# A change to a kernel

A Trainium2 kernel in raw Bass for eight cores. Each change is traced through the code before it is run; then its result is given, and at the end why.

## The inputs

From the reference program:

~~~python
kernel_name = 'mk_seq_postln_d1_jaxref_2048_e02376'
def setup_inputs(seed: int = 0):
    np.random.seed(seed)
    _w = jnp.asarray
    def _L0_attn_setup():
        import jax, jax.numpy as jnp
        import numpy as np
        D_MODEL = 2048
        NUM_HEADS = 16
        HEAD_DIM = D_MODEL // NUM_HEADS
        LAYER_IDX = 0
        NUM_LAYERS = 13
        REINIT_LAMBDA = 0.8
        def _heads(t, B, S):
            return t.reshape(B, S, NUM_HEADS, HEAD_DIM).transpose(0, 2, 1, 3)
        key = jax.random.key(seed)
        ks = jax.random.split(key, 8)
        B, S = (2, 2048)
        x = jax.random.normal(ks[0], (B, S, D_MODEL), dtype=jnp.float32)
        init = 1.0 / np.sqrt(D_MODEL)
        def w(k):
            return jax.random.uniform(k, (D_MODEL, D_MODEL), dtype=jnp.float32, minval=-init, maxval=init)
        lam_init = REINIT_LAMBDA * ((LAYER_IDX + 1) / NUM_LAYERS)
        return {'x': x, 'q1_w': w(ks[1]), 'k1_w': w(ks[2]), 'q2_w': w(ks[3]), 'k2_w': w(ks[4]), 'v_w': w(ks[5]), 'o_w': w(ks[6]), 'lambda_param': jnp.full((NUM_HEADS,), lam_init, dtype=jnp.float32)}
    _L0_attn_in = _L0_attn_setup()
    def _L0_ffn_setup():
        import jax, jax.numpy as jnp
        import numpy as np
        EPS = 1e-07
        def per_token_quant_int8(x, eps=EPS):
            absmax = jnp.max(jnp.abs(x), axis=-1, keepdims=True)
            scale = jnp.maximum(absmax, eps) / 127.0
            q = jnp.clip(jnp.round(x / scale), -128, 127).astype(jnp.int8)
            return (q, scale)
        key = jax.random.key(seed)
        k1, k2, k3, k4 = jax.random.split(key, 4)
        B, S, IN, OUT = (4, 4096, 2048, 2048)
        x = jax.random.normal(k1, (B, S, IN), dtype=jnp.float32)
        weight = jax.random.randint(k2, (OUT, IN), -127, 128, dtype=jnp.int32).astype(jnp.int8)
        w_scale = jax.random.uniform(k3, (OUT, 1), dtype=jnp.float32) * 0.01 + 0.0001
        bias = jax.random.normal(k4, (OUT,), dtype=jnp.float32)
        return {'x': x, 'weight': weight, 'w_scale': w_scale, 'bias': bias}
    _L0_ffn_in = _L0_ffn_setup()
    _d = {
        "L0_attn_x": _L0_attn_in["x"],
        "L0_attn_q1_w": _L0_attn_in["q1_w"],
        "L0_attn_k1_w": _L0_attn_in["k1_w"],
        "L0_attn_q2_w": _L0_attn_in["q2_w"],
        "L0_attn_k2_w": _L0_attn_in["k2_w"],
        "L0_attn_v_w": _L0_attn_in["v_w"],
        "L0_attn_o_w": _L0_attn_in["o_w"],
        "L0_attn_lambda_param": _L0_attn_in["lambda_param"],
        "L0_ffn_weight": _L0_ffn_in["weight"],
        "L0_ffn_w_scale": _L0_ffn_in["w_scale"],
        "L0_ffn_bias": _L0_ffn_in["bias"],
    }
    _x0 = _d["L0_attn_x"]
    _d["L0_attn_x"] = jax.random.normal(jax.random.fold_in(jax.random.key(seed), 1), (8, 2048, 2048), dtype=_x0.dtype)
    del _x0
    return _d
~~~

## The kernel

This version passes the check below.

~~~python
from contextlib import ExitStack
import numpy as np
import concourse.bass as bass
import concourse.mybir as mybir
from concourse.bass_utils import run_bass_kernel_spmd
F32 = mybir.dt.float32
BF16 = mybir.dt.bfloat16
F16 = mybir.dt.float16
I8 = mybir.dt.int8
AX = mybir.AxisListType.X
OP = mybir.AluOpType
AF = mybir.ActivationFunctionType
D = 2048
S = 2048
H = 16
NC_ = 16
NT = 16
NB = 4
NM = 5
GPH = NB * NM
NSTEP = H * NT
WSLOTS = 7
PVLAG = 8
NPC = 4
PCH = NC_ // NPC
NPRE = 3
HC = H - 1
FILL = (3, 12, 9, 0, 3, 12, 12, 12, 3, 12, 12, 12, 3, 12, 12, 12)
TB_MAJOR = (0, H - 1)
INV_SQRT_HD = 1.0 / np.sqrt(128.0)
MAGIC = 12582912.0
LN_EPS = 1e-5
Q_EPS = 1e-7
INV_D = 1.0 / 2048.0
INV127 = 1.0 / 127.0
def group_of(h, grp):
    if h in TB_MAJOR:
        return grp // NM, grp % NM
    return grp % NB, grp // NB
def group_at(h, tb, m):
    return GPH * h + (tb * NM + m if h in TB_MAJOR else m * NB + tb)
def fill_units():
    units, g = [], 0
    for i in range(NPRE):
        for qr in range(4):
            units.append([(i, qr, g, c) for c in range(HC if i == 0 else H)])
            g += 1
    for a, b, n in ((0, 1, 12), (4, 5, HC)):
        units[a], units[b] = units[a][:n] + units[b][:n], units[a][n:] + units[b][n:]
    return [u for grp in units for u in grp]
FUNITS = fill_units()
NFG = 4 * NPRE
FREST = sum(FILL)
FMID = (FREST + len(FUNITS)) // 2
def first_moment(i):
    return i + 1 if i <= NPRE else 2 * i - 1
def first_col(i):
    return 4 if 1 <= i < NPRE else 0
def last_moment(i):
    return i + 5 if i < 2 else min(2 * i + 4, i + NT + 1)
def fill_span(qt):
    return sum(FILL[:qt]), sum(FILL[:qt + 1])
def fill_groups(lo, hi):
    return [u[2] for u in FUNITS[lo:hi] if u[3] == (HC if u[0] == 0 else H) - 1]
def build_program():
    nc = bass.Bass("TRN2", target_bir_lowering=False)
    xt_d = nc.dram_tensor("xT", [NB, 128, NC_ * 512], F32, kind="ExternalInput").ap()
    x_d = nc.dram_tensor("x", [NT, 4, 128, 512], F32, kind="ExternalInput").ap()
    w_d = nc.dram_tensor("wqkv", [H * NM, NPC, 128, PCH * 128], F32, kind="ExternalInput").ap()
    wo_d = nc.dram_tensor("wo", [NC_, 4, 128, 512], F32, kind="ExternalInput").ap()
    wf_d = nc.dram_tensor("wffn", [NC_, 4, 128, 512], I8, kind="ExternalInput").ap()
    wob_d = nc.dram_tensor("wob", [NC_, 4, 128, 512], BF16).ap()
    wsb_d = nc.dram_tensor("wsb", [128, D], F32, kind="ExternalInput").ap()
    bb_d = nc.dram_tensor("bb", [128, D], F32, kind="ExternalInput").ap()
    lam_d = nc.dram_tensor("lam", [128, H], F32, kind="ExternalInput").ap()
    out_d = nc.dram_tensor("out", [S, D], F32, kind="ExternalOutput").ap()
    osc_d = nc.dram_tensor("osc", [NT, 128, HC * 128], BF16).ap()
    with ExitStack() as top:
        E = top.enter_context
        def sems(*names):
            return [E(nc.semaphore(n)) for n in names]
        sLAM, = sems("sLAM")
        sX = [sems(*[f"sX{tb}{p}" for p in range(NPC)]) for tb in range(NB)]
        sW = sems(*[f"sW{i}" for i in range(WSLOTS)])
        sPJ, sEV, sS, sEXP, sST, sD, sPV, sOE, sVT = sems(
            "sPJ", "sEV", "sS", "sEXP", "sST", "sD", "sPV", "sOE", "sVT")
        sDT = sems("sDT0", "sDT1", "sDT2", "sDT3")
        sOW = sems("sOW0", "sOW1")
        sWC, = sems("sWC")
        sWO = sems("sWO0", "sWO1", "sWO2", "sWO3")
        sWF = sems("sWF0", "sWF1", "sWF2", "sWF3")
        sCB, sOC0, sOC1 = sems("sCB", "sOC0", "sOC1")
        sOC = [sOC0, sOC1]
        sPU, sPX, sOF0, sOF1 = sems("sPU", "sPX", "sOF0", "sOF1")
        sOF = [sOF0, sOF1]
        sXI = sems("sXI0", "sXI1", "sXI2", "sXI3")
        sXJ = sems("sXJ0", "sXJ1", "sXJ2", "sXJ3")
        sOS = sems("sOS0", "sOS1", "sOS2", "sOS3")
        sTQ = sems("sTQ0", "sTQ1")
        sA, sF, sZ, sSQ, sQ, sZ2, sVC, sNF, sNL, sNE, sVAR, sSD, sRN, sGC, sFE = sems(
            "sA", "sF", "sZ", "sSQ", "sQ", "sZ2", "sVC", "sNF", "sNL", "sNE", "sVAR", "sSD", "sRN", "sGC", "sFE")
        scale_all = E(nc.sbuf_tensor("scale_all", [128, NT], F32))
        o15 = E(nc.sbuf_tensor("o15", [128, S], BF16))
        xw = E(nc.sbuf_tensor("xw", [128, NC_ * S], BF16))
        psS = [E(nc.psum_tensor("psS0", [128, 1024], F32)), E(nc.psum_tensor("psS1", [128, 1024], F32))]
        psP = E(nc.psum_tensor("psP", [128, 1024], F32))
        psO = E(nc.psum_tensor("psO", [128, 1024], F32))
        blk = E(nc.Block())
        with ExitStack() as pc:
            C = pc.enter_context
            xr1 = C(nc.sbuf_tensor("xr1", [128, D], F32))
            oc1 = C(nc.sbuf_tensor("oc1", [128, HC * 128], BF16))
            st = C(nc.sbuf_tensor("st", [128, 24], F32))
            stp = C(nc.sbuf_tensor("stp", [128, 4 * NPRE], F32))
            mv = C(nc.sbuf_tensor("mv", [128, 4], F32))
            lv = C(nc.sbuf_tensor("lv", [128, 16], F32))
            xr0 = C(nc.sbuf_tensor("xr0", [128, D], F32))
            xr = [xr0, xr1, C(nc.sbuf_tensor("xr2", [128, D], F32))]
            wfa = C(nc.sbuf_tensor("wfa", [128, 4 * D], BF16))
            oc = [C(nc.sbuf_tensor("oc0", [128, HC * 128], BF16)), oc1]
            wfb = C(nc.sbuf_tensor("wfb", [128, (NC_ - 4) * D], BF16))
            xr.append(C(nc.sbuf_tensor("xr3", [128, D], F32)))
            wsb = C(nc.sbuf_tensor("wsb_sb", [128, D], F32))
            bb = C(nc.sbuf_tensor("bb_sb", [128, D], F32))
            qb = C(nc.sbuf_tensor("qb", [128, D], BF16))
            tf = C(nc.sbuf_tensor("tf", [128, 1024], F32))
            qt_ = [C(nc.sbuf_tensor("qT0", [128, NC_, 128], BF16))]
            f16 = C(nc.sbuf_tensor("f16", [128, 1024], F16))
            qt_.append(C(nc.sbuf_tensor("qT1", [128, NC_, 128], BF16)))
            dump = C(nc.sbuf_tensor("dump", [128, 1024], BF16))
        with ExitStack() as pa:
            A = pa.enter_context
            wr = A(nc.sbuf_tensor("wr", [128, WSLOTS * 2048], BF16))
            qk = [A(nc.sbuf_tensor("qk0", [128, 4 * S], BF16))]
            vt = A(nc.sbuf_tensor("vt", [128, 2 * S], BF16))
            vv = [A(nc.sbuf_tensor("vv0", [128, NT, 128], BF16))]
            p1 = A(nc.sbuf_tensor("p1", [128, 4 * S], BF16))
            p2 = A(nc.sbuf_tensor("p2", [128, 3 * S], BF16))
            dt = [A(nc.sbuf_tensor("dt0", [128, NT, 512], BF16)), A(nc.sbuf_tensor("dt1", [128, NT, 512], BF16))]
            qk.append(A(nc.sbuf_tensor("qk1", [128, 4 * S], BF16)))
            vv.append(A(nc.sbuf_tensor("vv1", [128, NT, 128], BF16)))
            ot = A(nc.sbuf_tensor("ot", [128, 1024], BF16))
            lam_sb = A(nc.sbuf_tensor("lam_sb", [128, H], F32))
            neglam = A(nc.sbuf_tensor("neglam", [128, H], F32))
            acc = A(nc.sbuf_tensor("acc", [128, 16], F32))
            ss = A(nc.sbuf_tensor("ss", [128, 4], F32))
            rr = A(nc.sbuf_tensor("rr", [128, 4], F32))
            gg = A(nc.sbuf_tensor("gg", [128, 2], F32))
            def add_fill(ve, g):
                i, qr = g // 4, g % 4
                ve.wait_ge(sPU, g + 1)
                if qr == 0:
                    ve.wait_ge(sXI[i], 16)
                z = xr[i][:, qr * 512:(qr + 1) * 512]
                ve.scalar_tensor_tensor(z, psP[:, (g % 2) * 512:(g % 2) * 512 + 512], 1.0, z, OP.mult, OP.add,
                                        accum_out=stp[:, g:g + 1]).then_inc(sPX, 1)
            banks = [psP[:, 0:512], psP[:, 512:1024], psO[:, 0:512], psO[:, 512:1024],
                     psS[0][:, 0:512], psS[0][:, 512:1024], psS[1][:, 0:512], psS[1][:, 512:1024]]
            def vturned(h):
                return 16 * (NB + h)
            def wcount(i):
                return 16 * (i // WSLOTS + (0 if i % WSLOTS < NM else 1))
            def wf_at(c, lo, hi):
                return wfa[:, c * D + lo:c * D + hi] if c < 4 else wfb[:, (c - 4) * D + lo:(c - 4) * D + hi]
            def dest(h, tb, m):
                if m == 0:
                    return vt[:, (h % 2) * S + tb * 512:(h % 2) * S + (tb + 1) * 512]
                return qk[h % 2][:, (m - 1) * S + tb * 512:(m - 1) * S + (tb + 1) * 512]
            @blk.gpsimd
            def _(g):
                def wload(i):
                    g.dma_start(
                        out=wr[:, (i % WSLOTS) * 2048:(i % WSLOTS + 1) * 2048].rearrange("p (q t) -> p q t", q=NPC),
                        in_=w_d[i].rearrange("q p t -> p q t")).then_inc(sW[i % WSLOTS], 16)
                def xpiece(tb, p):
                    w = PCH * 512
                    g.dma_start(out=xw[:, tb * 8192 + p * w:tb * 8192 + (p + 1) * w],
                                in_=xt_d[tb][:, p * w:(p + 1) * w]).then_inc(sX[tb][p], 16)
                def wpiece(i, p):
                    w = PCH * 128
                    g.dma_start(out=wr[:, i * 2048 + p * w:i * 2048 + (p + 1) * w],
                                in_=w_d[i, p]).then_inc(sX[0][p], 16)
                for n in range(NB * NPC):
                    tb, p = n // NPC, n % NPC
                    if tb >= 1:
                        ob, op = (n - 3) // NPC, (n - 3) % NPC
                        g.wait_ge(sX[ob][op], 16 * (NM + 1) if ob == 0 else 16)
                    xpiece(tb, p)
                    if tb == 0:
                        for i in range(NM):
                            wpiece(i, p)
                wload(5)
                wload(6)
                for i in range(WSLOTS, H * NM):
                    old = i - WSLOTS
                    freed = group_at(old // NM, NB - 1, old % NM) + 1
                    g.wait_ge(sPJ, max(freed, GPH + 2 * old) if old < 2 * WSLOTS else freed)
                    if wcount(i) > 16:
                        g.wait_ge(sW[i % WSLOTS], wcount(i) - 16)
                    wload(i)
                    if i % 4 == 0 and i >= 16:
                        g.dma_start(out=wob_d[i // 4 - 4], in_=wo_d[i // 4 - 4]).then_inc(sWC, 16)
            @blk.sync
            def _(sy):
                sy.dma_start(out=lam_sb[:], in_=lam_d).then_inc(sLAM, 16)
                def vtrans(h, tb, n):
                    sy.wait_ge(sEV, group_at(h, tb + n - 1, 0) + 1)
                    if tb == 0:
                        if h >= 2:
                            sy.wait_ge(sPV, NB * (h - 1))
                        if h >= 1:
                            sy.wait_ge(sVT, vturned(h - 1))
                    sy.dma_start_transpose(out=vv[h % 2][:, 4 * tb:4 * (tb + n), :],
                                           in_=vt[:, (h % 2) * S + tb * 512:(h % 2) * S + (tb + n) * 512]
                                           ).then_inc(sVT, 16)
                def dtrans(s):
                    b, j = s // 4, s % 4
                    sy.wait_ge(sD, s + 1)
                    if b >= 1:
                        sy.wait_ge(sDT[j], 16 * b)
                    if b >= 2:
                        sy.wait_ge(sPV, b - 1)
                    sy.dma_start_transpose(
                        out=dt[b % 2][:, :, j * 128:(j + 1) * 128],
                        in_=p1[:, j * S:(j + 1) * S]).then_inc(sDT[j], 16)
                def owrite(b):
                    h, qb = b // 4, b % 4
                    sy.wait_ge(sOE, b + 1)
                    if b >= 2:
                        sy.wait_ge(sOW[b % 2], 16 * (b // 2))
                    sy.dma_start(
                        out=osc_d[qb * 4:qb * 4 + 4, :, h * 128:(h + 1) * 128].rearrange("j p t -> p j t"),
                        in_=ot[:, (b % 2) * 512:(b % 2) * 512 + 512].rearrange("p (j t) -> p j t", j=4),
                    ).then_inc(sOW[b % 2], 16)
                def vstep(h):
                    return max((group_at(h, NB - 1, 0) - GPH * h + 1) * NC_ // 20, PVLAG - 3)
                for tb in range(NB):
                    vtrans(0, tb, 1)
                for s in range(NSTEP):
                    dtrans(s)
                    if s // NT + 1 < H and s % NT == vstep(s // NT + 1):
                        vtrans(s // NT + 1, 0, NB)
                    if s % 4 == 3 and s >= PVLAG + 1 and (s - PVLAG - 1) // 4 < NB * HC:
                        owrite((s - PVLAG - 1) // 4)
            @blk.tensor
            def _(te):
                def proj_first(tb, p, m):
                    g = tb * NM + m
                    if m == 0:
                        if tb == 0 and p == 0:
                            te.wait_ge(sX[0][1], 16 * (NM + 1))
                        te.wait_ge(sX[tb][p], 16 * (NM + 1) if tb == 0 else 16)
                    if p == 0 and g >= 8:
                        te.wait_ge(sEV, g - 7)
                    for c in range(p * PCH, (p + 1) * PCH):
                        mm = te.matmul(banks[g % 8], wr[:, m * 2048 + c * 128:m * 2048 + (c + 1) * 128],
                                       xw[:, tb * 8192 + c * 512:tb * 8192 + (c + 1) * 512],
                                       start=(c == 0), stop=(c == NC_ - 1))
                    if p == NPC - 1:
                        mm.then_inc(sPJ, 1)
                def proj(h, u):
                    grp, c = u // NC_, u % NC_
                    tb, m = group_of(h, grp)
                    g, i = GPH * h + grp, NM * h + m
                    if c == 0:
                        if tb == 0:
                            te.wait_ge(sW[i % WSLOTS], wcount(i))
                        te.wait_ge(sEV, max(g - 1, GPH))
                    mm = te.matmul(
                        psP[:, (g % 2) * 512:(g % 2) * 512 + 512],
                        wr[:, (i % WSLOTS) * 2048 + c * 128:(i % WSLOTS) * 2048 + (c + 1) * 128],
                        xw[:, tb * 8192 + c * 512:tb * 8192 + (c + 1) * 512],
                        start=(c == 0), stop=(c == NC_ - 1))
                    if c == NC_ - 1:
                        mm.then_inc(sPJ, 1)
                def score(s, j):
                    h, qt = s // NT, s % NT
                    a, half = j // 2, j % 2
                    k = 4 * s + j
                    if qt == 0:
                        te.wait_ge(sEV, group_at(h, NB - 1, 2 * a + 2) + 1)
                    if k >= 2:
                        te.wait_ge(sEXP, k - 1)
                    q = qk[h % 2][:, 2 * a * S + qt * 128:2 * a * S + (qt + 1) * 128]
                    for n in range(2):
                        k0 = (2 * a + 1) * S + half * 1024 + n * 512
                        mm = te.matmul(psS[k % 2][:, n * 512:(n + 1) * 512], q,
                                       qk[h % 2][:, k0:k0 + 512], start=True, stop=True)
                    mm.then_inc(sS, 1)
                def pv(b, kt):
                    h = b // 4
                    if kt == 0:
                        for j in range(4):
                            te.wait_ge(sDT[j], 16 * (b + 1))
                        te.wait_ge(sVT, vturned(h))
                        if b >= 2:
                            te.wait_ge(sOE, b - 1)
                    mm = te.matmul(psO[:, (b % 2) * 512:(b % 2) * 512 + 512],
                                   vv[h % 2][:, kt, :], dt[b % 2][:, kt, :],
                                   start=(kt == 0), stop=(kt == NT - 1))
                    if kt == NT - 1:
                        mm.then_inc(sPV, 1)
                for tb in range(NB):
                    for p in range(NPC):
                        for m in range(NM):
                            proj_first(tb, p, m)
                def fill(n):
                    i, qr, g, c = FUNITS[n]
                    if c == 0:
                        if g % 4 == 0:
                            te.wait_ge(sOF[i % 2], 16 * (i // 2 + 1))
                        te.wait_ge(sEV, GPH * H)
                        if g >= 2:
                            te.wait_ge(sPX, g - 1)
                    if g == 0 and c % 4 == 0:
                        te.wait_ge(sWO[c // 4], 64)
                    if c == HC:
                        te.wait_ge(sOE, NB * HC + 1)
                        lhs = o15[:, i * 128:(i + 1) * 128]
                    else:
                        lhs = oc[i % 2][:, c * 128:(c + 1) * 128]
                    last = c == (HC if i == 0 else H) - 1
                    mm = te.matmul(psP[:, (g % 2) * 512:(g % 2) * 512 + 512], lhs,
                                   xw[:, c * D + qr * 512:c * D + (qr + 1) * 512], start=(c == 0), stop=last)
                    if last:
                        mm.then_inc(sPU, 1)
                for s in range(NSTEP):
                    h, qt = s // NT, s % NT
                    for j in range(4):
                        score(s, j)
                        if h + 1 < H:
                            for u in range(qt * 20 + j * 5, qt * 20 + j * 5 + 5):
                                proj(h + 1, u)
                        else:
                            u0, u1 = fill_span(qt)
                            for u in range(u0 + (u1 - u0) * j // 4, u0 + (u1 - u0) * (j + 1) // 4):
                                fill(u)
                        if s >= PVLAG and (s - PVLAG) % 4 == 0:
                            for kt in range(4 * j, 4 * j + 4):
                                pv((s - PVLAG) // 4, kt)
                for kt in range(NT):
                    pv(NB * H - 2, kt)
                for u in range(FREST, FMID):
                    fill(u)
                for half in range(2):
                    te.wait_ge(sEXP, 4 * NSTEP - 1 + half)
                    te.wait_ge(sOE, NB * HC + 1)
                    for n in range(2):
                        mm = te.matmul(psS[half][:, n * 512:(n + 1) * 512], o15[:, 0:128],
                                       xw[:, HC * D + half * 1024 + n * 512:HC * D + half * 1024 + (n + 1) * 512],
                                       start=True, stop=True)
                    mm.then_inc(sA, 1)
                for u in range(FMID, len(FUNITS)):
                    fill(u)
                for kt in range(NT):
                    pv(NB * H - 1, kt)
            @blk.scalar
            def _(sc):
                def oevac(b):
                    sc.wait_ge(sPV, b + 1)
                    if 2 <= b < NB * HC:
                        sc.wait_ge(sOW[b % 2], 16 * (b // 2))
                    sc.copy(ot[:, (b % 2) * 512:(b % 2) * 512 + 512] if b < NB * HC
                            else o15[:, (b % NB) * 512:(b % NB) * 512 + 512],
                            psO[:, (b % 2) * 512:(b % 2) * 512 + 512]).then_inc(sOE, 1)
                for s in range(NSTEP):
                    for j in range(4):
                        k = 4 * s + j
                        a, half = j // 2, j % 2
                        if j == 0 and s >= 4:
                            sc.wait_ge(sDT[s % 4], 16 * (s // 4))
                        if j == 2 and s >= 3:
                            sc.wait_ge(sD, s - 2)
                        sc.wait_ge(sS, k + 1)
                        base = (s % 4) * S if a == 0 else (s % 3) * S
                        out = (p1 if a == 0 else p2)[:, base + half * 1024:base + half * 1024 + 1024]
                        sc.activation(out, psS[k % 2][:], AF.Exp, scale=INV_SQRT_HD,
                                      accum_out=acc[:, (s % 4) * 4 + j:(s % 4) * 4 + j + 1]).then_inc(sEXP, 1)
                        if j == 1 and s >= PVLAG + 1 and (s - PVLAG - 1) % 4 == 0:
                            oevac((s - PVLAG - 1) // 4)
            @blk.vector
            def _(ve):
                def evac(g):
                    h, grp = g // GPH, g % GPH
                    tb, m = group_of(h, grp)
                    ve.wait_ge(sPJ, g + 1)
                    if tb == 0 and m == 0 and h >= 2:
                        ve.wait_ge(sVT, vturned(h - 2))
                    src = banks[g % 8] if h == 0 else psP[:, (g % 2) * 512:(g % 2) * 512 + 512]
                    ve.tensor_copy(dest(h, tb, m), src).then_inc(sEV, 1)
                def combine(s):
                    h, r = s // NT, s % 2
                    a4 = (s % 4) * 4
                    pa_, pb_ = p1[:, (s % 4) * S:(s % 4 + 1) * S], p2[:, (s % 3) * S:(s % 3 + 1) * S]
                    ve.wait_ge(sEXP, 4 * s + 4)
                    ve.tensor_tensor(ss[:, 2 * r:2 * r + 2], acc[:, a4:a4 + 4:2], acc[:, a4 + 1:a4 + 4:2],
                                     OP.add).then_inc(sST, 1)
                    ve.wait_ge(sST, 4 * s + 1)
                    ve.reciprocal(rr[:, 2 * r:2 * r + 2], ss[:, 2 * r:2 * r + 2]).then_inc(sST, 1)
                    ve.wait_ge(sST, 4 * s + 2)
                    ve.tensor_scalar(gg[:, r:r + 1], rr[:, 2 * r + 1:2 * r + 2], neglam[:, h:h + 1], None,
                                     OP.mult).then_inc(sST, 1)
                    ve.tensor_scalar(pa_, pa_, rr[:, 2 * r:2 * r + 1], None, OP.mult).then_inc(sST, 1)
                    ve.wait_ge(sST, 4 * s + 4)
                    ve.scalar_tensor_tensor(pa_, pb_, gg[:, r:r + 1], pa_, OP.mult, OP.add).then_inc(sD, 1)
                ve.wait_ge(sLAM, 16)
                ve.tensor_scalar(neglam[:], lam_sb[:], -1.0, None, OP.mult)
                for g in range(GPH):
                    evac(g)
                for s in range(NSTEP):
                    h, qt = s // NT, s % NT
                    if s >= 1:
                        combine(s - 1)
                    if h + 1 < H:
                        for grp in range(qt * 20 // NC_, (qt + 1) * 20 // NC_):
                            evac(GPH * (h + 1) + grp)
                    else:
                        for g in fill_groups(*fill_span(qt)):
                            add_fill(ve, g)
                combine(NSTEP - 1)
                for g in fill_groups(FREST, FMID):
                    add_fill(ve, g)
        def moments(e, tick, n, scol, col, late=0):
            e.wait_ge(sSQ, 2 * n)
            m, x2 = mv[:, 0:1], mv[:, 1:2]
            var, r0, t = (lv[:, col + j:col + j + 1] for j in range(3))
            r, nb = lv[:, col + 4:col + 5], lv[:, col + 5:col + 6]
            tick(e.tensor_tensor(mv[:, 2:4], st[:, scol:scol + 2], st[:, scol + 2:scol + 4], OP.add))
            tick(e.tensor_scalar(mv[:, 0:2], mv[:, 2:4], INV_D, None, OP.mult))
            tick(e.tensor_tensor(t, m, m, OP.mult))
            tick(e.tensor_tensor(t, x2, t, OP.subtract))
            if late:
                e.tensor_scalar(var, t, LN_EPS, None, OP.add).then_inc(sVAR, 1)
                e.wait_ge(sSD, late)
                tick(e.reciprocal(r0, lv[:, col + 3:col + 4]))
            else:
                tick(e.tensor_scalar(var, t, LN_EPS, None, OP.add))
                tick(e.tensor_tensor(r0, var, lv[:, 15:16], OP.pow))
            tick(e.tensor_tensor(t, r0, r0, OP.mult))
            tick(e.tensor_tensor(t, t, var, OP.mult))
            tick(e.tensor_scalar(t, t, -0.5, 1.5, OP.mult, OP.add))
            tick(e.tensor_tensor(r, r0, t, OP.mult))
            tick(e.tensor_tensor(t, m, r, OP.mult))
            e.tensor_scalar(nb, t, -1.0, None, OP.mult).then_inc(sRN, 1)
        psA = psS
        psF = [[psP, psO], psS]
        @blk.gpsimd
        def _(g):
            def woload(c):
                g.wait_ge(sPJ, group_at(H - 1, c // 4, NM - 1) + 1)
                g.dma_start(out=xw[:, c * D:(c + 1) * D].rearrange("p (q t) -> p q t", q=4),
                            in_=wob_d[c].rearrange("q p t -> p q t")).then_inc(sWO[c // 4], 16)
            def ocfirst(i):
                b = NB * (HC - 1) + i // 4
                g.wait_ge(sOW[b % 2], 16 * (b // 2 + 1))
                if i >= 2:
                    g.wait_ge(sPU, 4 * (i - 1))
                    g.wait_ge(sOF[i % 2], 16 * (i // 2))
                g.dma_start(out=oc[i % 2][:], in_=osc_d[i]).then_inc(sOF[i % 2], 16)
            def xload(i):
                g.dma_start(out=xr[i % 4][:].rearrange("p (q t) -> p q t", q=4),
                            in_=x_d[i].rearrange("q p t -> p q t")).then_inc(sXI[i % 4], 16)
            def wfload(c):
                g.dma_start(out=wf_at(c, 0, D).rearrange("p (q t) -> p q t", q=4),
                            in_=wf_d[c].rearrange("q p t -> p q t")).then_inc(sWF[c // 4], 16)
            def at_step(h, qt):
                g.wait_ge(sS, 4 * (NT * h + qt))
            g.wait_ge(sPJ, GPH * HC)
            at_step(HC - 1, 1)
            xload(0)
            g.wait_ge(sWC, 16 * NC_)
            for c in range(8):
                at_step(HC - 1, 4 + c)
                woload(c)
            g.wait_ge(sVT, vturned(HC - 1))
            ocfirst(0)
            for c in range(8, 12):
                at_step(HC - 1, 12 + (c - 8) // 2)
                woload(c)
            for c in range(12, 15):
                woload(c)
            at_step(HC, 3)
            woload(15)
            ocfirst(1)
            at_step(HC, 5)
            xload(1)
            at_step(HC, 8)
            ocfirst(2)
            at_step(HC, 9)
            xload(2)
            ocfirst(3)
            at_step(HC, NT)
            g.wait_ge(sVT, vturned(HC))
            g.wait_ge(sPV, NB * HC)
            for c in range(6):
                wfload(c)
            g.wait_ge(sPV, NB * H - 1)
            for c in range(14, 16):
                wfload(c)
            g.wait_ge(sD, NSTEP)
            for c in range(11, 14):
                wfload(c)
            gn = [0]
            def tick(inst):
                gn[0] += 1
                inst.then_inc(sGC, 1)
                g.wait_ge(sGC, gn[0])
            def first(i):
                if 1 <= i < NPRE:
                    g.wait_ge(sPX, 4 * i + 4)
                    tick(g.tensor_tensor(st[:, 4:8:2], stp[:, 4 * i:4 * i + 2], stp[:, 4 * i + 2:4 * i + 4], OP.add))
                moments(g, tick, first_moment(i), first_col(i), 0)
            tick(g.memset(lv[:, 15:16], -0.5))
            first(0)
            for j in range(4):
                g.wait_ge(sDT[j], 16 * NSTEP // 4)
            for c in range(6, 11):
                wfload(c)
            first(1)
            first(2)
            first(3)
            for i in range(NT - 1):
                moments(g, tick, last_moment(i), 8 + 4 * (i % 2), 8)
                if 1 <= i < NT - 3:
                    first(i + 3)
        @blk.sync
        def _(sy):
            def ocload(i):
                if i == 4:
                    sy.wait_ge(sPU, NFG)
                else:
                    sy.wait_ge(sA, 2 * (i - 3))
                if i >= 6:
                    sy.wait_ge(sOC[i % 2], 16 * (i // 2 - 2))
                sy.dma_start(out=oc[i % 2][:], in_=osc_d[i]).then_inc(sOC[i % 2], 16)
            def qtrans(i):
                sy.wait_ge(sQ, 2 * (i + 1))
                if i >= 2:
                    sy.wait_ge(sF, 2 * (i - 1))
                    sy.wait_ge(sTQ[i % 2], 16 * (i // 2))
                sy.dma_start_transpose(out=qt_[i % 2][:], in_=qb[:]).then_inc(sTQ[i % 2], 16)
            def xload(i):
                sy.wait_ge(sOS[i % 4], 32 * (i // 4))
                sy.dma_start(out=xr[i % 4][:].rearrange("p (q t) -> p q t", q=4),
                             in_=x_d[i].rearrange("q p t -> p q t")).then_inc(sXJ[i % 4], 16)
            def store(i):
                for half in range(2):
                    if i == NT - 1 and half == 1:
                        sy.wait_ge(sNE, 1)
                    else:
                        sy.wait_ge(sNL, 2 * i + half + 1)
                    sy.dma_start(out=out_d[i * 128:(i + 1) * 128, half * 1024:(half + 1) * 1024],
                                 in_=xr[i % 4][:, half * 1024:(half + 1) * 1024]).then_inc(sOS[i % 4], 16)
            sy.wait_ge(sOW[0], 16 * NB * HC // 2)
            sy.wait_ge(sOW[1], 16 * NB * HC // 2)
            ocload(4)
            sy.wait_ge(sPV, NB * H)
            sy.dma_start(out=xr[3][:].rearrange("p (q t) -> p q t", q=4),
                         in_=x_d[3].rearrange("q p t -> p q t")).then_inc(sXJ[3], 16)
            sy.dma_start(out=wsb[:], in_=wsb_d).then_inc(sCB, 16)
            sy.dma_start(out=bb[:], in_=bb_d).then_inc(sCB, 16)
            qtrans(0)
            qtrans(1)
            for i in range(NT):
                if i + 2 < NT:
                    qtrans(i + 2)
                store(i)
                if i + 4 < NT:
                    xload(i + 4)
                if i + 5 < NT:
                    ocload(i + 5)
            for r in range(4):
                sy.wait_ge(sOS[r], 32 * NT // 4)
        @blk.tensor
        def _(te):
            def outproj(i):
                if i == NPRE:
                    te.wait_ge(sOF[i % 2], 16 * (i // 2 + 1))
                else:
                    te.wait_ge(sOC[i % 2], 16 * (i // 2 - 1))
                te.wait_ge(sOE, NB * HC + 1 + i // 4)
                for half in range(2):
                    te.wait_ge(sZ, 2 * (i - NPRE) + half + 1)
                    for c in range(NC_):
                        lhs = (o15[:, i * 128:(i + 1) * 128] if c == HC else
                               oc[i % 2][:, c * 128:(c + 1) * 128])
                        for n in range(2):
                            mm = te.matmul(
                                psA[half][:, n * 512:(n + 1) * 512], lhs,
                                xw[:, c * D + half * 1024 + n * 512:c * D + half * 1024 + (n + 1) * 512],
                                start=(c == 0), stop=(c == NC_ - 1))
                    mm.then_inc(sA, 1)
            def product(i, half, c, n):
                return te.matmul(
                    psF[i == NT - 2][half][:, n * 512:(n + 1) * 512],
                    qt_[i % 2][:, c, :],
                    wf_at(c, half * 1024 + n * 512, half * 1024 + (n + 1) * 512),
                    start=(c == 0), stop=(c == NC_ - 1))
            def ffn(i):
                te.wait_ge(sTQ[i % 2], 16 * (i // 2 + 1))
                for half in range(2):
                    if i == 0:
                        te.wait_ge(sPX, NFG)
                        te.wait_ge(sOE, NB * H)
                    elif i == NT - 2:
                        te.wait_ge(sZ, 2 * (NT - NPRE + 1))
                    elif i == NT - 1:
                        te.wait_ge(sFE, 2 * (i - 2) + half + 1)
                    else:
                        te.wait_ge(sFE, 2 * (i - 1) + half + 1)
                    if i == NT - 1 and half == 1:
                        for n in range(2):
                            for c in range(NC_):
                                mm = product(i, half, c, n)
                            mm.then_inc(sF, 1)
                        continue
                    for c in range(NC_):
                        if i == 0 and half == 0 and c % 4 == 0:
                            te.wait_ge(sWF[c // 4], 64)
                        for n in range(2):
                            mm = product(i, half, c, n)
                    mm.then_inc(sF, 1)
            outproj(NPRE)
            outproj(NPRE + 1)
            for i in range(NT):
                ffn(i)
                if i >= 2 and i + NPRE < NT:
                    outproj(i + NPRE)
        @blk.scalar
        def _(sc):
            nsq = [0]
            def squares(i, lo, hi, col):
                nsq[0] += 1
                if nsq[0] >= 2:
                    sc.wait_ge(sSQ, nsq[0] - 1)
                sc.activation(dump[:, 0:hi - lo], xr[i % 4][:, lo:hi], AF.Square,
                              accum_out=st[:, col:col + 1]).then_inc(sSQ, 1)
            def normalise(i, half, n, col, sem):
                sc.wait_ge(sRN, n)
                y = xr[i % 4][:, half * 1024:(half + 1) * 1024]
                sc.activation(y, y, AF.Identity, scale=lv[:, col + 4:col + 5],
                              bias=lv[:, col + 5:col + 6]).then_inc(sem, 1)
            def first_norm(i):
                for half in range(2):
                    if 1 <= i < NPRE:
                        sc.wait_ge(sPX, 4 * i + 2 * half + 2)
                    else:
                        sc.wait_ge(sZ, 2 * (i if i == 0 else i - NPRE + 1) + half + 1)
                    squares(i, half * 1024, (half + 1) * 1024, first_col(i) + 2 * half + 1)
                for half in range(2):
                    normalise(i, half, first_moment(i), 0, sNF)
            def last_squares(i, k, lo, hi):
                sc.wait_ge(sZ2, 2 * i + k + 1)
                squares(i, lo, hi, 8 + 4 * (i % 2) + 2 * k + 1)
            first_norm(0)
            for b in range(NB * H - 2, NB * H):
                sc.wait_ge(sPV, b + 1)
                sc.copy(o15[:, (b % NB) * 512:(b % NB + 1) * 512],
                        psO[:, (b % 2) * 512:(b % 2 + 1) * 512]).then_inc(sOE, 1)
            first_norm(1)
            first_norm(2)
            first_norm(3)
            for i in range(NT - 1):
                last_squares(i, 0, 0, 1024)
                last_squares(i, 1, 1024, 2048)
                if i == NT - 2:
                    last_squares(NT - 1, 0, 0, 1024)
                normalise(i, 0, last_moment(i), 8, sNL)
                normalise(i, 1, last_moment(i), 8, sNL)
                if 1 <= i < NT - 3:
                    first_norm(i + 3)
            last_squares(NT - 1, 1, 1024, 1536)
            last_squares(NT - 1, 2, 1536, 2048)
            sc.wait_ge(sVAR, 1)
            sc.activation(lv[:, 11:12], lv[:, 8:9], AF.Sqrt).then_inc(sSD, 1)
            normalise(NT - 1, 0, 2 * NT, 8, sNL)
        @blk.vector
        def _(ve):
            vn = [0]
            def tick(inst):
                vn[0] += 1
                inst.then_inc(sVC, 1)
            def fence():
                ve.wait_ge(sVC, vn[0])
            def settle(inst):
                tick(inst)
                fence()
            def add_x(i, half):
                k = 2 * (i if i == 0 else i - NPRE + 1) + half
                ve.wait_ge(sA, k + 1)
                if half == 0:
                    if i == 0:
                        ve.wait_ge(sPX, 4)
                    elif i == NPRE:
                        ve.wait_ge(sXJ[i], 16)
                    else:
                        ve.wait_ge(sXJ[i % 4], 16 * (i // 4 + (1 if i % 4 == NPRE else 0)))
                z = xr[i % 4][:, half * 1024:(half + 1) * 1024]
                ve.scalar_tensor_tensor(z, psA[half][:], 1.0, z, OP.mult, OP.add,
                                        accum_out=st[:, 2 * half:2 * half + 1]).then_inc(sZ, 1)
            def quantise(i):
                y = xr[i % 4][:]
                am, inv = lv[:, 6:7], lv[:, 7:8]
                ve.wait_ge(sNF, 2 * i + 2)
                tick(ve.tensor_reduce(am, y, AX, OP.max, apply_absolute_value=True))
                fence()
                tick(ve.tensor_scalar(scale_all[:, i:i + 1], am, Q_EPS, INV127, OP.max, OP.mult))
                fence()
                tick(ve.reciprocal(inv, scale_all[:, i:i + 1]))
                fence()
                if i >= 1:
                    ve.wait_ge(sTQ[(i - 1) % 2], 16 * ((i - 1) // 2 + 1))
                for half in range(2):
                    hs = slice(half * 1024, (half + 1) * 1024)
                    tick(ve.tensor_scalar(tf[:], xr[i % 4][:, hs], inv, MAGIC, OP.mult, OP.add))
                    fence()
                    ve.tensor_scalar(qb[:, hs], tf[:], MAGIC, None, OP.subtract).then_inc(sQ, 1)
                    ve.wait_ge(sQ, 2 * i + half + 1)
            def add_ffn(i, k, lo, hi):
                z, w = xr[i % 4][:, lo:hi], hi - lo
                c = 8 + 4 * (i % 2) + 2 * k
                if i >= 2:
                    ve.wait_ge(sNL, 2 * (i - 1))
                ve.wait_ge(sF, 2 * i + k + 1)
                ve.scalar_tensor_tensor(tf[:, 0:w], psF[i == NT - 2][lo // 1024][:, lo % 1024:lo % 1024 + w],
                                        scale_all[:, i:i + 1], wsb[:, lo:hi], OP.mult, OP.mult).then_inc(sFE, 1)
                ve.wait_ge(sFE, 2 * i + k + 1)
                tick(ve.tensor_tensor(f16[:, 0:w], tf[:, 0:w], bb[:, lo:hi], OP.add))
                fence()
                ve.scalar_tensor_tensor(z, f16[:, 0:w], 1.0, z, OP.mult, OP.add,
                                        accum_out=st[:, c:c + 1]).then_inc(sZ2, 1)
                ve.wait_ge(sZ2, 2 * i + k + 1)
            add_x(0, 0)
            add_x(0, 1)
            for grp in fill_groups(FMID, len(FUNITS)):
                add_fill(ve, grp)
            quantise(0)
            quantise(1)
            add_x(NPRE, 0)
            add_x(NPRE, 1)
            quantise(2)
            ve.wait_ge(sCB, 32)
            for i in range(NT):
                if i == NT - 3:
                    quantise(NT - 1)
                add_ffn(i, 0, 0, 1024)
                if i < NT - 1:
                    add_ffn(i, 1, 1024, 2048)
                if i == 0:
                    quantise(3)
                if 2 <= i < NT - 3:
                    quantise(i + 2)
                if 1 <= i < NT - 3:
                    add_x(i + 3, 0)
                    add_x(i + 3, 1)
            add_ffn(NT - 1, 1, 1024, 1536)
            add_ffn(NT - 1, 2, 1536, 2048)
            ve.wait_ge(sSQ, 4 * NT + 1)
            settle(ve.tensor_tensor(st[:, 14:16], st[:, 14:16], st[:, 16:18], OP.add))
            moments(ve, settle, 2 * NT, 12, 8, 1)
            ve.wait_ge(sRN, 2 * NT)
            y = xr[(NT - 1) % 4][:, 1024:2048]
            ve.tensor_scalar(y, y, lv[:, 12:13], lv[:, 13:14], OP.mult, OP.add).then_inc(sNE, 1)
    return nc
_NC_CACHE = None
def kernel(L0_attn_x, L0_attn_q1_w, L0_attn_k1_w, L0_attn_q2_w, L0_attn_k2_w,
           L0_attn_v_w, L0_attn_o_w, L0_attn_lambda_param,
           L0_ffn_weight, L0_ffn_w_scale, L0_ffn_bias):
    global _NC_CACHE
    B = L0_attn_x.shape[0]
    def head_major(w):
        wt = np.ascontiguousarray(np.asarray(w).T)
        return wt.reshape(16, 128, 16, 128).transpose(2, 1, 0, 3)
    parts = [head_major(w) for w in (L0_attn_v_w, L0_attn_q1_w, L0_attn_k1_w,
                                     L0_attn_q2_w, L0_attn_k2_w)]
    wqkv = np.stack(parts, axis=1).reshape(16 * 5, 128, 4, 4 * 128)
    wqkv = np.ascontiguousarray(wqkv.transpose(0, 2, 1, 3))
    def quarters(a):
        return np.ascontiguousarray(a.reshape(16, 128, 4, 512).transpose(0, 2, 1, 3))
    wo = quarters(np.asarray(L0_attn_o_w).T)
    wffn = quarters(np.asarray(L0_ffn_weight).T)
    wsb = np.ascontiguousarray(np.broadcast_to(
        np.asarray(L0_ffn_w_scale)[:, 0][None, :], (128, 2048)))
    bb = np.ascontiguousarray(np.broadcast_to(
        np.asarray(L0_ffn_bias)[None, :], (128, 2048)))
    lam = np.ascontiguousarray(np.broadcast_to(
        np.asarray(L0_attn_lambda_param)[None, :], (128, 16)))
    if _NC_CACHE is None:
        _NC_CACHE = build_program()
    nc = _NC_CACHE
    in_maps = []
    for b in range(B):
        xb = np.ascontiguousarray(np.asarray(L0_attn_x[b]))
        xt = xb.T.reshape(16, 128, 4, 512).transpose(2, 1, 0, 3)
        in_maps.append({
            "xT": np.ascontiguousarray(xt).reshape(4, 128, 16 * 512),
            "x": quarters(xb),
            "wqkv": wqkv, "wo": wo, "wffn": wffn,
            "wsb": wsb, "bb": bb, "lam": lam,
        })
    res = run_bass_kernel_spmd(nc, in_maps, core_ids=list(range(8)))
    out = np.stack([np.asarray(r["out"]) for r in res.results], axis=0)
    return out.astype(np.float32)
~~~

## The check

Each version is built for the chip and then run in the instruction-level simulator with its race detector on. The run must end, and the outputs must be finite and agree with the reference within bounds. A version can fail by a data race, a semaphore race, a deadlock, NaN or inf, wrong values, a read of memory that it has not written, or a refusal by the build. The simulator fills memory that was never written with NaN and refuses most reads of bytes that still belong to an earlier tile.

## Change 1, to the kernel above

~~~diff
--- before.py
+++ after.py
@@ -97,8 +97,8 @@
         sXJ = sems("sXJ0", "sXJ1", "sXJ2", "sXJ3")
         sOS = sems("sOS0", "sOS1", "sOS2", "sOS3")
         sTQ = sems("sTQ0", "sTQ1")
-        sA, sF, sZ, sSQ, sQ, sZ2, sVC, sNF, sNL, sNE, sVAR, sSD, sRN, sGC, sFE = sems(
-            "sA", "sF", "sZ", "sSQ", "sQ", "sZ2", "sVC", "sNF", "sNL", "sNE", "sVAR", "sSD", "sRN", "sGC", "sFE")
+        sA, sF, sZ, sSQ, sQ, sZ2, sVC, sNF, sNL, sNE, sNH, sVAR, sSD, sRE, sRN, sGC, sFE = sems(
+            "sA", "sF", "sZ", "sSQ", "sQ", "sZ2", "sVC", "sNF", "sNL", "sNE", "sNH", "sVAR", "sSD", "sRE", "sRN", "sGC", "sFE")
         scale_all = E(nc.sbuf_tensor("scale_all", [128, NT], F32))
         o15 = E(nc.sbuf_tensor("o15", [128, S], BF16))
         xw = E(nc.sbuf_tensor("xw", [128, NC_ * S], BF16))
@@ -422,17 +422,17 @@
                     add_fill(ve, g)
         def moments(e, tick, n, scol, col, late=0):
             e.wait_ge(sSQ, 2 * n)
-            m, x2 = mv[:, 0:1], mv[:, 1:2]
-            var, r0, t = (lv[:, col + j:col + j + 1] for j in range(3))
-            r, nb = lv[:, col + 4:col + 5], lv[:, col + 5:col + 6]
-            tick(e.tensor_tensor(mv[:, 2:4], st[:, scol:scol + 2], st[:, scol + 2:scol + 4], OP.add))
-            tick(e.tensor_scalar(mv[:, 0:2], mv[:, 2:4], INV_D, None, OP.mult))
+            mx, lx = (stp[:, 0:4], stp[:, 4:10]) if late else (mv[:], lv[:, col:col + 6])
+            m, x2 = mx[:, 0:1], mx[:, 1:2]
+            var, r0, t, sd, r, nb = (lx[:, j:j + 1] for j in range(6))
+            tick(e.tensor_tensor(mx[:, 2:4], st[:, scol:scol + 2], st[:, scol + 2:scol + 4], OP.add))
+            tick(e.tensor_scalar(mx[:, 0:2], mx[:, 2:4], INV_D, None, OP.mult))
             tick(e.tensor_tensor(t, m, m, OP.mult))
             tick(e.tensor_tensor(t, x2, t, OP.subtract))
             if late:
                 e.tensor_scalar(var, t, LN_EPS, None, OP.add).then_inc(sVAR, 1)
                 e.wait_ge(sSD, late)
-                tick(e.reciprocal(r0, lv[:, col + 3:col + 4]))
+                tick(e.reciprocal(r0, sd))
             else:
                 tick(e.tensor_scalar(var, t, LN_EPS, None, OP.add))
                 tick(e.tensor_tensor(r0, var, lv[:, 15:16], OP.pow))
@@ -441,7 +441,7 @@
             tick(e.tensor_scalar(t, t, -0.5, 1.5, OP.mult, OP.add))
             tick(e.tensor_tensor(r, r0, t, OP.mult))
             tick(e.tensor_tensor(t, m, r, OP.mult))
-            e.tensor_scalar(nb, t, -1.0, None, OP.mult).then_inc(sRN, 1)
+            e.tensor_scalar(nb, t, -1.0, None, OP.mult).then_inc(sRE if late else sRN, 1)
         psA = psS
         psF = [[psP, psO], psS]
         @blk.gpsimd
@@ -478,28 +478,19 @@
                 at_step(HC - 1, 12 + (c - 8) // 2)
                 woload(c)
             for c in range(12, 15):
+                at_step(HC, c - 12)
                 woload(c)
-            at_step(HC, 3)
+            at_step(HC, 4)
+            ocfirst(1)
+            at_step(HC, 6)
             woload(15)
-            ocfirst(1)
-            at_step(HC, 5)
+            at_step(HC, 8)
             xload(1)
-            at_step(HC, 8)
+            at_step(HC, 10)
             ocfirst(2)
-            at_step(HC, 9)
+            at_step(HC, 12)
             xload(2)
             ocfirst(3)
-            at_step(HC, NT)
-            g.wait_ge(sVT, vturned(HC))
-            g.wait_ge(sPV, NB * HC)
-            for c in range(6):
-                wfload(c)
-            g.wait_ge(sPV, NB * H - 1)
-            for c in range(14, 16):
-                wfload(c)
-            g.wait_ge(sD, NSTEP)
-            for c in range(11, 14):
-                wfload(c)
             gn = [0]
             def tick(inst):
                 gn[0] += 1
@@ -511,12 +502,18 @@
                     tick(g.tensor_tensor(st[:, 4:8:2], stp[:, 4 * i:4 * i + 2], stp[:, 4 * i + 2:4 * i + 4], OP.add))
                 moments(g, tick, first_moment(i), first_col(i), 0)
             tick(g.memset(lv[:, 15:16], -0.5))
-            first(0)
             for j in range(4):
                 g.wait_ge(sDT[j], 16 * NSTEP // 4)
-            for c in range(6, 11):
+            g.wait_ge(sVT, vturned(HC))
+            g.wait_ge(sPV, NB * H - 1)
+            for c in range(4):
+                wfload(c)
+            first(0)
+            for c in range(4, 8):
                 wfload(c)
             first(1)
+            for c in range(8, NC_):
+                wfload(c)
             first(2)
             first(3)
             for i in range(NT - 1):
@@ -545,8 +542,8 @@
                              in_=x_d[i].rearrange("q p t -> p q t")).then_inc(sXJ[i % 4], 16)
             def store(i):
                 for half in range(2):
-                    if i == NT - 1 and half == 1:
-                        sy.wait_ge(sNE, 1)
+                    if i == NT - 1:
+                        sy.wait_ge(sNE if half else sNH, 1)
                     else:
                         sy.wait_ge(sNL, 2 * i + half + 1)
                     sy.dma_start(out=out_d[i * 128:(i + 1) * 128, half * 1024:(half + 1) * 1024],
@@ -564,7 +561,7 @@
             for i in range(NT):
                 if i + 2 < NT:
                     qtrans(i + 2)
-                store(i)
+                store(i if i < NT - 2 else 2 * NT - 3 - i)
                 if i + 4 < NT:
                     xload(i + 4)
                 if i + 5 < NT:
@@ -665,15 +662,17 @@
                 last_squares(i, 1, 1024, 2048)
                 if i == NT - 2:
                     last_squares(NT - 1, 0, 0, 1024)
+                    last_squares(NT - 1, 1, 1024, 1536)
+                    last_squares(NT - 1, 2, 1536, 2048)
+                    sc.wait_ge(sVAR, 1)
+                    sc.activation(stp[:, 7:8], stp[:, 4:5], AF.Sqrt).then_inc(sSD, 1)
+                    sc.wait_ge(sRE, 1)
+                    y = xr[(NT - 1) % 4][:, 0:1024]
+                    sc.activation(y, y, AF.Identity, scale=stp[:, 8:9], bias=stp[:, 9:10]).then_inc(sNH, 1)
                 normalise(i, 0, last_moment(i), 8, sNL)
                 normalise(i, 1, last_moment(i), 8, sNL)
                 if 1 <= i < NT - 3:
                     first_norm(i + 3)
-            last_squares(NT - 1, 1, 1024, 1536)
-            last_squares(NT - 1, 2, 1536, 2048)
-            sc.wait_ge(sVAR, 1)
-            sc.activation(lv[:, 11:12], lv[:, 8:9], AF.Sqrt).then_inc(sSD, 1)
-            normalise(NT - 1, 0, 2 * NT, 8, sNL)
         @blk.vector
         def _(ve):
             vn = [0]
@@ -719,7 +718,7 @@
             def add_ffn(i, k, lo, hi):
                 z, w = xr[i % 4][:, lo:hi], hi - lo
                 c = 8 + 4 * (i % 2) + 2 * k
-                if i >= 2:
+                if 2 <= i:
                     ve.wait_ge(sNL, 2 * (i - 1))
                 ve.wait_ge(sF, 2 * i + k + 1)
                 ve.scalar_tensor_tensor(tf[:, 0:w], psF[i == NT - 2][lo // 1024][:, lo % 1024:lo % 1024 + w],
@@ -735,9 +734,9 @@
             for grp in fill_groups(FMID, len(FUNITS)):
                 add_fill(ve, grp)
             quantise(0)
-            quantise(1)
             add_x(NPRE, 0)
             add_x(NPRE, 1)
+            quantise(1)
             quantise(2)
             ve.wait_ge(sCB, 32)
             for i in range(NT):
@@ -758,9 +757,9 @@
             ve.wait_ge(sSQ, 4 * NT + 1)
             settle(ve.tensor_tensor(st[:, 14:16], st[:, 14:16], st[:, 16:18], OP.add))
             moments(ve, settle, 2 * NT, 12, 8, 1)
-            ve.wait_ge(sRN, 2 * NT)
+            ve.wait_ge(sRE, 1)
             y = xr[(NT - 1) % 4][:, 1024:2048]
-            ve.tensor_scalar(y, y, lv[:, 12:13], lv[:, 13:14], OP.mult, OP.add).then_inc(sNE, 1)
+            ve.tensor_scalar(y, y, stp[:, 8:9], stp[:, 9:10], OP.mult, OP.add).then_inc(sNE, 1)
     return nc
 _NC_CACHE = None
 def kernel(L0_attn_x, L0_attn_q1_w, L0_attn_k1_w, L0_attn_q2_w, L0_attn_k2_w,
~~~

### Trace

1. The hunks, in order.
 - The `sems` line adds `sNH` and `sRE`.
 - `moments`: the late form uses `stp[:, 0:4]` and `stp[:, 4:10]` in place of `mv` and `lv`, and signals `sRE` in place of `sRN`.
 - Pool queue: `at_step(HC, c - 12)` before `woload(12..14)`; `ocfirst(1)` at step 4, `woload(15)` moved from step 3 to step 6, `xload(1)` to 8, `ocfirst(2)` to 10, `xload(2)`/`ocfirst(3)` to 12. The early `wfload` groups are removed.
 - Pool queue, later: `wfload` 0–3, `first(0)`, 4–7, `first(1)`, 8–15.
 - Sync: `store` waits on `sNH`/`sNE` for tile 15, and stores 15 before 14.
 - Scalar: squares, Sqrt and half-0 normalisation of tile 15 move into trip 14.
 - Vector: `2 <= i` respelled, `quantise(1)` after `add_x(NPRE, ·)`, the tail uses `sRE` and `stp`.

2. Names and space. Two semaphores on top of about 84 stay below the 256 on the core, of which some are reserved. `stp` holds `4 * NPRE` = 12 fp32 columns, so `4:10` fits, and no buffer grows. This closes by size.

3. Late moments. Does another engine still own `stp`? `lx` columns 0–5 are `stp` 4–9, in the order var, r0, t, sd, r, nb. Scalar reads `stp[:, 4:5]`, writes 7, then reads 8 and 9; this matches. The fill sums in `stp` are last read by Pool in `first(1)` and `first(2)`, which signal `sRN`. Scalar's later normalisations raise `sNL`, which Vector awaits in `add_ffn`. The old readers are therefore ordered before the new writes.

4. Late waits. Vector waits `sSQ` for `4 * NT + 1` = 65: first squares give 32, tiles 0–14 give 30, tile 15 gives 3. Scalar in trip 14 raises all 65 before it waits `sVAR`, so no cycle arises there. Vector's `add_ffn(15, ·)` needs `sNL` 28, which normalising tile 13 provides. Pool's moment 31 needs `sSQ` 62, and nobody awaits `sRN` 32 any longer. Sequence closes.

5. Stores. Trip 14 gives `2*16-3-14` = 15 and trip 15 gives 14. `sNH` and `sNE` each rise once; tile 14 needs `sNL` 29 and 30, which its two normalisations give. The final counts on `sOS` stay 128 each.

6. Moved `wfload`. What do the removed waits leave uncovered? With byte offsets taken from the start of the two overlaid groups, `wfa` covers 28672–45056 and `wfb` 48896–98048. Beneath them lie `qk0`, `vt`, `vv0`, `p1`, `p2` and part of `dt0`. The new block waits all four `sDT` at 1024 (which follows `sD` 256, hence the last reads of `p1` and `p2`), the last `sVT`, and `sPV` 63, whose block 62 was the last reader of `dt0`. Block 63 uses `dt1`, at 102400 and above, and `vv1`. The region is free.

7. Vector order. `add_x(3, ·)` needs `sA` 3 and 4 from `outproj(3)`, which stands before every `ffn` on the tensor queue. `quantise(1)` needs `sNF` 4 and the transpose of tile 0; neither needs Vector past `add_x(3)`. No cycle here.

8. Pool steps in head 15. `at_step(h, qt)` is `g.wait_ge(sS, 4 * (NT * h + qt))`. For h = 15: step 0 is 960, step 2 is 968, step 4 is 976, step 6 is 984. `woload` raises `sWO[c // 4]` by 16, so chunks 12–14 bring `sWO[3]` to 48, and chunk 15, now behind `sS >= 984`, brings it to 64. The tensor queue awaits it with `if g == 0 and c % 4 == 0: te.wait_ge(sWO[c // 4], 64)`. Question: does the tensor engine reach g = 0, c = 12 before it has issued the scores that lift `sS` to 984?

9. The order of `FUNITS`. Groups 0 and 1 belong to tile 0 and hold `HC` = 15 units each. The swap `(0, 1, 12)` makes the first list group 0 c 0–11 and group 1 c 0–11, 24 units at indices 0–23. Index 24 is group 0, c = 12.

10. The pace of `FILL`. It begins `(3, 12, 9, 0, 3, ...)`; sums before qt 0..5 are 0, 3, 15, 24, 24, 27. Step qt = 4 covers units 24–26. The inner range is `u0 + (u1 - u0) * j // 4`: j = 0 gives 24..24, empty; j = 1 gives 24 + 0 to 24 + 6//4 = 25, so unit 24 is issued after `score(244, 1)`.

11. `sS` at that point. Each `score(s, j)` increments once, with k = 4s + j. After k = 4·244 + 1 = 977 the count is 978. The next score, k = 978, stands behind `fill(24)` on the same queue, and waits in that queue hold what follows them. Pool has passed 976 and issued `ocfirst(1)`, whose `sOW` target for block 56 is 16·29, reached through the sync queue without this fill. It then stands at 984.

12. Can anything else release either side? `sS` is incremented only in `score`, on the tensor queue. `sWO[3]` is incremented only by `woload(12..15)`, on the Pool queue. Tensor waits for `sWO[3]` 64, held at 48; Pool waits for `sS` 984, held at 978. In the former order `woload(15)` followed `at_step(HC, 3)` = 972, below 978, and `FILL` is untouched by the diff. The cycle holds on any timing.

13. The other moved loads. `ocfirst(1)` serves tile 1, `xload(1)` its x; their fills start after group 3, beyond unit 24, so the run never gets that far.

14. Weighing. The late-moment, store and `wfload` rewrites trace clean, and up to step 244 the changed code only delays `woload(12..14)`, so no earlier race or stale read appears. The forecast is a stop in head 15, query tile 4: tensor held on `sWO[3]`, Pool held on `sS`, certain on every schedule.

Verdict before the run: it deadlocks (chance of passing: 2 in 100).

### Result

The version deadlocked.

~~~text
DeadlockException: Deadlock detected!
simulate(): machine quiescent with 5 timeline(s) still parked — deadlock:
  Core 0: PE waits for PL, PL waits for PE.
  Core 0: PE is stuck at I-11444 (EventSemaphore, just before kernel.py:323): sWO3 (Sem143) is 48 and must be >= 64. PL I-17666 (DMACopy, kernel.py:451) would add 16, but comes 2 instructions after I-17664, where PL is stuck.
  Core 0: PL is stuck at I-17664 (EventSemaphore, just before kernel.py:451): sS (Sem126) is 978 and must be >= 984. PE I-11452 (Matmult, kernel.py:287) would add 1, but comes 8 instructions after I-11444, where PE is stuck; 45 more instructions would add to it.
  Core 0: ACT is stuck at I-14501 (EventSemaphore, just before kernel.py:377): sS (Sem126) is 978 and must be >= 979. PE I-11452 (Matmult, kernel.py:287) would add 1, but comes 8 instructions after I-11444, where PE is stuck; 45 more instructions would add to it.
  Core 0: DVE is stuck at I-17476 (EventSemaphore, just before kernel.py:155): sPU (Sem151) is 0 and must be >= 1. PE I-11461 (Matmult, kernel.py:323) would add 1, but comes 17 instructions after I-11444, where PE is stuck; 11 more instructions would add to it.
  Core 0: SP is stuck at I-1535 (EventSemaphore, just before kernel.py:223): sD (Sem129) is 244 and must be >= 245. DVE I-17487 (TensorScalarPtr, kernel.py:405) would add 1, but comes 11 instructions after I-17476, where DVE is stuck; 11 more instructions would add to it.
~~~

## Trying a fix

Steps 8 to 12 found this fault: PE at `fill(24)` needs `sWO3` 64 but has 48, while PL awaits `sS` 984 at `at_step(HC, 6)` but has 978. Chunk 15 must be issued by count 978. Giving it step 3, count 972, keeps the new spacing.

~~~diff
--- before.py
+++ after.py
@@ -478,11 +478,9 @@
                 at_step(HC - 1, 12 + (c - 8) // 2)
                 woload(c)
-            for c in range(12, 15):
+            for c in range(12, 16):
                 at_step(HC, c - 12)
                 woload(c)
             at_step(HC, 4)
             ocfirst(1)
-            at_step(HC, 6)
-            woload(15)
             at_step(HC, 8)
             xload(1)
~~~

Chunks 12 to 15 now follow counts 960, 964, 968 and 972, all below 978, so `sWO[3]` reaches 64. `ocfirst(1)` and `xload(1)` precede unit 60, issued at count 992; `ocfirst(2)` and `xload(2)` precede unit 124. The extra risk is a fault hidden behind the stop, in the `wfload` overlay, the earlier `add_x(NPRE, ·)`, the reuse of `stp` or the store order. Recounted waits cover each, so passing is likely. Chance of passing: 88 in 100.

The patched version passed the check.

The run confirms the cure, in the simulator only, not on a chip: chunk 15 no longer waits for scores that stand behind the fill awaiting it. Only its later start, query tile 6, is given up: its threshold is again the 972 of the kernel before the change. The other waits that change 1 added on the Pool queue, such as those before `woload(12)` to `woload(14)`, stay. The forecast's "`xload(1)` precede unit 60" is false, and likewise for `xload(2)` and unit 124: those units wait for `sOF`; `sXI` holds only Vector's `add_fill`.

## Why change 1 failed

The deciding rule comes from the code: a load that the tensor queue awaits must not itself wait for scores that stand later in that queue. Before the change the threshold of `woload(15)` was met by scores issued ahead of the first wait for it, so the tensor queue could stand at that wait while the load ran. A chip would hang too: by the code these two waits cannot be met whatever the timing.

The trace in hindsight. Steps 8 to 12 decided it, and they hold. The recount of `FUNITS` and `FILL` agrees.

Step 14 has one false phrase: "the changed code only delays `woload(12..14)`". Up to step 244 the diff also holds `ocfirst(1)` back, from 972 to 976, and holds `woload(15)` behind 984.

The first result settles only the stall in head 15. The rewritten late moments, the stores and the moved `wfload` calls lie after it and were not reached in that version. The patched version keeps them unchanged and passed, so they ran there together, though none was tested alone.

To carry over. When loads on one queue are delayed by waits on another queue's progress counter, compute that counter's value at the point where the other queue first waits for the load; the load's threshold must not exceed it.
